# Layer norm, normalised linear attention and feed-forward block added to input

A Trainium2 kernel in raw Bass, and a series of changes to it. Each change is traced through the code, then its result is given.

The kernel handles 8 batches as two halves of 512 tokens each, with the first batch partly written out in `opening`, a `Fori` loop over the middle batches and the closing ones unrolled. Each half is normalised, transposed to channel-major form and split into high and low float32r parts, so that TensorE forms most products from three matmuls. TensorE runs the feed-forward and attention products into PSUM banks, ScalarE makes most of the high parts, VectorE makes most of the low parts and the statistics, and GpSimd takes further subtractions and adds. The sync queue loads `x_sb` and `y_sb`, moves transposed blocks and stores most of the result. Order between engines comes from named semaphores, many of whose counts grow with the half, tile or chunk.

## The inputs

The reference program's inputs, by name, type and shape:

~~~text
L0_attn_x: float32 [8, 1024, 256]
L0_attn_qkv_w: float32 [256, 768]
L0_attn_qkv_b: float32 [768]
L0_attn_proj_w: float32 [256, 256]
L0_attn_proj_b: float32 [256]
L0_ffn_W1: float32 [256, 1024]
L0_ffn_b1: float32 [1024]
L0_ffn_W2: float32 [1024, 256]
L0_ffn_b2: float32 [256]
~~~

## The kernel

This version passes the check below. Parts that the changes do not touch are left out, as marked.

~~~python
from contextlib import ExitStack
import numpy as np
import concourse.bass as bass
import concourse.mybir as mybir
F32, F32R = mybir.dt.float32, mybir.dt.float32r
ACT = mybir.ActivationFunctionType
ALU = mybir.AluOpType
AXIS = mybir.AxisListType
P = 128
BATCHES, TOKENS, C = 8, 1024, 256
HEADS = 16
D = C // HEADS
INTER = 1024
HALF = TOKENS // 2
TILES = HALF // P
PAIR = 2
PAIRS = TILES // PAIR
KC = C // P
JC = INTER // P
LN_EPS = 1e-5
NORM_EPS = 1e-12
RING = 4
PARTS = JC // 2
AHEAD = 2
BLOCK = 32
GROUPS = P // BLOCK
MOVES = GROUPS * GROUPS
def build(nc, x, qkv_w, qkv_b, proj_w, proj_b, w1, b1, w2, b2, out):
    x_halves = x.rearrange("b (u a p e) c -> (b u) p a (e c)", u=2, a=PAIRS, e=PAIR)
    x_tiles = x.rearrange("b (u t p) c -> (b u) p t c", u=2, t=TILES)
    out_tiles = out.rearrange("b (u t p) c -> (b u) p t c", u=2, t=TILES)
    x_blocked = x.rearrange("b (u f j) (q c) -> (b u) q j f c", u=2, j=BLOCK, q=GROUPS)
    out_blocked = out.rearrange("b (u f j) (q c) -> (b u) q j f c", u=2, j=BLOCK, q=GROUPS)
    ctx = ExitStack()
    with ctx:
        def sb(name, shape, dtype=F32):
            return ctx.enter_context(nc.sbuf_tensor(name, shape, dtype))
        def bank(name):
            return ctx.enter_context(nc.psum_tensor(name, [P, 512], F32))
        def sem(name):
            return ctx.enter_context(nc.semaphore(name))
        w1_hi, w1_lo = (sb(f"w1_{n}", [P, KC, INTER], F32R) for n in ("hi", "lo"))
        w2_hi, w2_lo = (sb(f"w2_{n}", [P, JC, KC, P], F32R) for n in ("hi", "lo"))
        wqk_hi, wqk_lo = (sb(f"wqk_{n}", [P, KC, 2 * C], F32R) for n in ("hi", "lo"))
# ... lines 45 to 110 left out
        kv_raw = kv_bank[:].rearrange("p (g w n) -> p g w n", g=KC, w=2)
        x_loaded = [sem(f"x_loaded{u}") for u in range(2)]
        x_first_loaded = sem("x_first_loaded")
        y_loaded = [sem(f"y_loaded{u}") for u in range(2)]
        w1_loaded = [sem(f"w1_loaded{part}") for part in range(PARTS)]
        w2_loaded = [sem(f"w2_loaded{n}") for n in range(3)]
        wqk_loaded, wvp_loaded = sem("wqk_loaded"), sem("wvp_loaded")
        rows_loaded, bias_o_loaded, bias_T_loaded = sem("rows_loaded"), sem("bias_o_loaded"), sem("bias_T_loaded")
        stored = [sem(f"stored{u}") for u in range(2)]
        const_set, ln_eps_set = sem("const_set"), sem("ln_eps_set")
        bias_out_ready, bias_T_ready = sem("bias_out_ready"), sem("bias_T_ready")
        second_raise_copied, w1_second_raised = sem("second_raise_copied"), sem("w1_second_raised")
        w1_raise_ready, qkv_raise_ready = sem("w1_raise_ready"), sem("qkv_raise_ready")
        qkv_rows_loaded = sem("qkv_rows_loaded")
        signs_set, warm_set, raise_rows_cleared = sem("signs_set"), sem("warm_set"), sem("raise_rows_cleared")
        w1_summed, w1_raised, w1_hi_ready, w1_ready = (sem(f"w1_{n}") for n in ("summed", "raised", "hi_ready", "lo_ready"))
        w1_first_hi_ready = sem("w1_first_hi_ready")
        wqk_raised, wqk_hi_ready, wqk_ready = (sem(f"wqk_{n}") for n in ("raised", "hi_ready", "lo_ready"))
        wv_raised = sem("wv_raised")
        w2_hi_ready, w2_ready = sem("w2_hi_ready"), sem("w2_ready")
        wvp_hi_ready, wvp_ready = sem("wvp_hi_ready"), sem("wvp_ready")
        ln_parts_done, ln_sums_done, ln_terms_done = (sem(f"ln_{n}_done") for n in ("parts", "sums", "terms"))
        ln_v_done, ln_y0_done, ln_e1_done, ln_e2_done, ln_rstd_done = (
            sem(f"ln_{n}_done") for n in ("v", "y0", "e1", "e2", "rstd"))
        ln_offset_done, xn_spread = sem("ln_offset_done"), sem("xn_spread")
        xn_done, xn_hi_done, xn_split_done = sem("xn_done"), sem("xn_hi_done"), sem("xn_split_done")
        xn_pair_spread = sem("xn_pair_spread")
        xT_pair_ready, xT_pair_hi_done, xT_pair_lo_done = (sem(f"xT_pair_{n}") for n in ("ready", "hi_done", "lo_done"))
        last_y_set = sem("last_y_set")
        x_transposed, x_moved, xT_ready = sem("x_transposed"), sem("x_moved"), sem("xT_ready")
        xT_hi_done, xT_lo_done = sem("xT_hi_done"), sem("xT_lo_done")
        qk_ready, qk_copied, qk_sq_done, qk_ss_done = (sem(f"qk_{n}") for n in ("ready", "copied", "sq_done", "ss_done"))
        qk_v_done, qk_y0_done, qk_e1_done, qk_e2_done, qk_rn_done = (
            sem(f"qk_{n}_done") for n in ("v", "y0", "e1", "e2", "rn"))
# ... lines 145 to 158 left out
        def wait(eng, semaphore, count):
            if not (isinstance(count, int) and count <= 0):
                eng.wait_ge(semaphore, count)
        def is_first(s):
            return isinstance(s, int) and s == 0
        def is_second(s):
            return isinstance(s, int) and s == 1
        def is_third(s):
            return isinstance(s, int) and s == 2
        def xn_of(s):
            return xn_first[:] if is_second(s) else y_sb[:, 0] if is_third(s) else xn[:]
        def by_tile(columns):
            return columns.rearrange("f (a p b) -> f a b p", a=PAIRS, b=PAIR)
        def in_pairs(columns):
            return columns.rearrange("f (a b p) -> f a b p", a=PAIRS, b=PAIR)
        def by_pair(tiles):
            return tiles.rearrange("p (a e) c -> p a (e c)", a=PAIRS)
        def by_block(rows):
            return rows.rearrange("p t c -> p (t c)").rearrange("p (f c) -> p f c", c=KC * BLOCK)
        def chunk_columns(j):
            return (slice(None), slice(None), slice(j * P, (j + 1) * P))
        def pair_tokens(a):
            return slice(a * PAIR * P, (a + 1) * PAIR * P)
        def part_columns(part):
            return (slice(None), slice(None), slice(part * 2 * P, (part + 1) * 2 * P))
        def by_chunk(columns):
            return columns.rearrange("p j (m k) -> p j k m", k=KC)
        def part_rows(part):
            return (slice(None), slice(part * 2, (part + 1) * 2))
        def all_batches(eng, opening, half, end, written_out=1):
            opening()
            half(0, 1, 1, False)
            end(0, False)
            with eng.Fori(1, BATCHES - written_out) as b:
                half(b, 2 * b, 0, False)
                half(b, 2 * b + 1, 1, False)
                end(b, False)
            for b in range(BATCHES - written_out, BATCHES):
                half(b, 2 * b, 0, b == BATCHES - 1)
                half(b, 2 * b + 1, 1, b == BATCHES - 1)
                end(b, b == BATCHES - 1)
        block = ctx.enter_context(nc.Block())
        @block.sync
        def _(sp):
            for n, loaded in enumerate((x_first_loaded, x_loaded[0])):
                sp.dma_start(x_sb[:, 0, 2 * n:2 * n + 2, :].rearrange("p e c -> p (e c)"), x_halves[0][:, n]).then_inc(loaded, 16)
            w1_by_chunk = w1.rearrange("(k p) n -> p k n", p=P)
            for part in range(PARTS):
                cols = part_columns(part)
                sp.dma_start(w1_raw[cols], w1_by_chunk[cols]).then_inc(w1_loaded[part], 16)
            w2_by_chunk = w2.rearrange("(j p) n -> p j n", p=P)
            sp.dma_start(w2_raw[:, 0:2], w2_by_chunk[:, 0:2]).then_inc(w2_loaded[0], 16)
            sp.dma_start(wqk_raw, qkv_w[:, 0:2 * C].rearrange("(k p) n -> p k n", p=P)).then_inc(wqk_loaded, 16)
            sp.dma_start(qkv_raise, qkv_b.partition_broadcast(P)).then_inc(qkv_rows_loaded, 16)
            sp.dma_start(qkv_first, qkv_w[0:1, :].rearrange("o n -> (o n)").partition_broadcast(P)).then_inc(qkv_rows_loaded, 16)
            sp.dma_start(w2_raw[:, 2:4], w2_by_chunk[:, 2:4]).then_inc(w2_loaded[1], 16)
            sp.dma_start(by_pair(x_sb[:, 1]), x_halves[1]).then_inc(x_loaded[1], 16)
            sp.dma_start(w2_raw[:, 4:JC], w2_by_chunk[:, 4:JC]).then_inc(w2_loaded[2], 16)
            def load_x(s, u):
                wait(sp, xn_spread if is_third(s) else xn_done, s - 1)
                if isinstance(s, int) and s == 2 * BATCHES - 1:
                    sp.dma_start(x_sb[:, u], x_tiles[s]).then_inc(x_loaded[u], 16)
                else:
                    sp.dma_start(by_pair(x_sb[:, u]), x_halves[s]).then_inc(x_loaded[u], 16)
            def load_y(b, u, last):
                wait(sp, stored[u], 16 * GROUPS * b)
                if last and u == 1:
                    sp.dma_start(y_sb[:, 1], x_tiles[2 * b + 1]).then_inc(y_loaded[1], 16)
                    return
                for q in range(GROUPS):
                    rows = slice(q * BLOCK, (q + 1) * BLOCK)
                    sp.dma_start(by_block(y_sb[rows, u]), x_blocked[2 * b + u][q]).then_inc(y_loaded[u], 16)
            def store_y(b, u):
                wait(sp, y_done, TILES * (2 * b + u + 1))
                for q in range(GROUPS):
                    rows = slice(q * BLOCK, (q + 1) * BLOCK)
                    sp.dma_start(out_blocked[2 * b + u][q], by_block(y_sb[rows, u])).then_inc(stored[u], 16)
            def move(blocks, to, moved):
                by_row = blocks.rearrange("p j k a c b -> p j (k a) (c b)")
                to_pairs = to.rearrange("f k (a n) -> f (k a) n", a=PAIRS)
                run = BLOCK * PAIR
                for g in range(GROUPS):
                    for j in range(GROUPS):
                        sp.dma_start(to_pairs[j * BLOCK:(j + 1) * BLOCK, :, g * run:(g + 1) * run],
                                     by_row[g * BLOCK:(g + 1) * BLOCK, j]).then_inc(moved, 16)
            def move_q(s, u):
                wait(sp, q_transposed, s + 1)
                if u == 0:
                    wait(sp, y_done, TILES * (s - 1))
                move(q_blocks, q_raw[u], q_moved)
            def move_x(s):
                wait(sp, x_transposed, s - 1)
                move(x_blocks, xT_raw[:], x_moved)
# ... lines 252 to 258 left out
            load_x(3, 1)
            def opening():
                load_x(4, 0)
                move_x(2)
                move_q(0, 0)
            def half(b, s, u, last):
                move_q(s, u)
                if not last:
# ... lines 267 to 269 left out
                if u == 0:
                    for stored_half in range(2):
                        store_y(b - 1, stored_half)
                if u == (0 if last else 1):
                    if isinstance(b, int) and b == 0:
                        sp.wait_ge(x_transposed, 1)
                        sp.wait_ge(xn_split_done, 3 * TILES)
                    for loaded_half in range(2):
                        load_y(b, loaded_half, last)
            def end(b, last):
                if not last:
                    return
                rows = out_tiles[2 * b + 1]
                sp.wait_ge(last_o_done, 1)
                sp.dma_start(rows[:, 0:2], y_sb[:, 1, 0:2, :]).then_inc(stored[1], 16)
                for t in range(2, TILES):
                    sp.wait_ge(last_o_done, t)
                    sp.dma_start(rows[:, t], y_sb[:, 1, t, :]).then_inc(stored[1], 16)
            all_batches(sp, opening, half, end, 3)
            sp.wait_ge(stored[0], 16 * GROUPS * BATCHES)
            sp.wait_ge(stored[1], 16 * (GROUPS * (BATCHES - 1) + 3))
        @block.gpsimd
        def _(pool):
            def split_xn(s, u):
                wait(pool, g_done, s - 1)
                wait(pool, xn_hi_done, s + 1)
                for t in range(TILES):
                    if t:
                        wait(pool, xn_split_done, TILES * s + t)
                    nc.gpsimd.tensor_tensor(xn_lo[:, u, t, :], xn_of(s)[:, t, :], xn_hi[:, u, t, :].bitcast(F32),
                                            ALU.subtract).then_inc(xn_split_done, 1)
            def add_last_bias(b):
                pool.wait_ge(y_loaded[1], 16 * (GROUPS * b + 1))
                nc.gpsimd.tensor_tensor(y_sb[:, 1], y_sb[:, 1],
                                        bias_out[:].unsqueeze(1).to_broadcast([P, TILES, C]),
                                        ALU.add).then_inc(last_y_set, 1)
            def add_rows(b, u):
                wait(pool, y_loaded[u], 16 * GROUPS * (b + 1))
                wait(pool, yT_spread, KC * (2 * b + u + 1))
                for t in range(TILES):
# ... lines 310 to 313 left out
            def w2_low(part):
                rows = part_rows(part)
                pool.wait_ge(w2_hi_ready, part + 1)
                nc.gpsimd.tensor_tensor(w2_lo[rows], by_chunk(w2_raw[rows]), w2_hi[rows].bitcast(F32),
                                        ALU.subtract).then_inc(w2_ready, 1)
            def less_first(cols):
                nc.gpsimd.tensor_tensor(qkv_raise[:, cols], qkv_raise[:, cols], qkv_first[:, cols],
                                        ALU.subtract).then_inc(qkv_raise_ready, 1)
# ... lines 322 to 335 left out
            for g in range(KC):
# ... lines 337 to 342 left out
                nc.gpsimd.affine_select(out=part, in_=part, compare_op=ALU.is_ge, fill=0.0, base=D - 1,
                                        pattern=[[D, heads_of_chunk], [0, D]],
                                        channel_multiplier=-1).then_inc(const_set, 1)
            def opening():
                second = part_columns(1)
                pool.wait_ge(second_raise_copied, 1)
                pool.wait_ge(w1_loaded[1], 16)
                pool.wait_ge(xn_spread, 1)
                nc.gpsimd.tensor_tensor(w1_raw[second], w1_raw[second],
                                        second_raise.unsqueeze(1).to_broadcast([P, KC, 2 * P]), ALU.add).then_inc(w1_second_raised, 1)
                pool.wait_ge(w1_ready, 4)
                w2_low(0)
                pool.wait_ge(qkv_rows_loaded, 32)
# ... lines 356 to 381 left out
                nc.gpsimd.tensor_tensor(proj_lo[:], proj_raw, proj_hi[:].bitcast(F32),
                                        ALU.subtract).then_inc(wvp_ready, 1)
            def half(b, s, u, last):
                if not last:
                    split_xn(s + 2, u)
                elif u == 0:
                    pool.wait_ge(bias_out_ready, 1)
                    add_last_bias(b)
            def end(b, last):
                if not last:
                    add_rows(b, 0)
                    add_rows(b, 1)
            all_batches(pool, opening, half, end)
        @block.scalar
        def _(act):
            def copy(to, what):
                return nc.scalar.activation(to, what, ACT.Copy)
            def ln_root(s):
                if isinstance(s, int):
                    wait(act, ln_terms_done, s + 1)
                    wait(act, ln_sums_done, s + 1)
                    nc.scalar.activation(ln_y0[:], ln_moments[:, :, 1], ACT.Abs_reciprocal_sqrt, bias=ln_eps[:]).then_inc(ln_y0_done, 1)
                    return
                wait(act, ln_v_done, s + 1)
                nc.scalar.activation(ln_y0[:], ln_v[:], ACT.Abs_reciprocal_sqrt).then_inc(ln_y0_done, 1)
            def normalise(s, u):
                wait(act, ln_offset_done, s)
                if is_third(s):
                    act.wait_ge(w1_ready, JC)
                elif isinstance(s, int) and s == 3:
                    act.wait_ge(xT_ready, KC)
# ... lines 413 to 423 left out
            def raise_first():
                act.wait_ge(xn_spread, 1)
                act.wait_ge(xT_pair_ready, KC)
                act.wait_ge(xT_ready, KC)
                nc.scalar.activation(xn[:, :, 0:1], xn[:, :, 0:1], ACT.Identity, bias=1.0).then_inc(xn_done, 1)
            def xn_high(s, u):
                wait(act, xn_done, s + 1)
                wait(act, g_done, s - 1)
                copy(xn_hi[:, u], xn_of(s)).then_inc(xn_hi_done, 1)
            def xT_high_pair(a, k):
                if a == 0:
                    act.wait_ge(xT_pair_ready, k + 1)
                else:
                    act.wait_ge(xT_ready, k + 1)
                to, transposed = xT_hi[:, 0, k, pair_tokens(a)], pair_banks[a][k][:, 0:PAIR * P]
                if k == 0:
                    done = nc.scalar.activation(to, transposed, ACT.Identity, bias=ident[:, 0:1])
                else:
                    done = copy(to, transposed)
                done.then_inc(xT_pair_hi_done if a == 0 else xT_hi_done, 1)
            def xT_high_first(s, u, k):
                wait(act, xT_ready, KC * s + k + 1)
                copy(xT_hi[:, u, k, :], first_banks[u][k][:]).then_inc(xT_hi_done, 1)
            def xT_high(s, u):
                wait(act, x_moved, 16 * MOVES * (s - 1))
                for k in range(KC):
                    copy(in_pairs(xT_hi[:, u, k, :]), by_tile(xT_raw[:, k, :])).then_inc(xT_hi_done, 1)
            def qk_out(s, u, t):
                wait(act, qk_ready, TILES * s + t + 1)
                wait(act, qk_ss_done, TILES * s + t - 1)
                nc.scalar.activation(qk_sq[:, t % 2, :], v_bank[t % 2][:], ACT.Square).then_inc(qk_sq_done, 1)
                if t == 0:
# ... lines 456 to 459 left out
                    elif is_second(s):
                        act.wait_ge(w2_ready, PARTS)
                copy(qk[u][:, t, :], v_bank[t % 2][:]).then_inc(qk_copied, 1)
            def qk_root(s):
                wait(act, qk_v_done, s + 1)
                nc.scalar.activation(qk_y0[:], qk_v[:], ACT.Abs_reciprocal_sqrt).then_inc(qk_y0_done, 1)
            def k_high(s, u):
                wait(act, k_done, s + 1)
                wait(act, g_done, s)
                copy(k_hi, qk[u][:, :, C:2 * C]).then_inc(k_hi_done, 1)
            def h_high(s, j):
                wait(act, h_ready, JC * s + j + 1)
                nc.scalar.activation(h_hi[:, j % RING, :], w_bank[j % 2][:], ACT.Relu).then_inc(h_done, 1)
            def qT_high(s, u):
                wait(act, q_moved, 16 * MOVES * (s + 1))
                for k in range(KC):
                    copy(in_pairs(qT_hi[:, u, k, :]), by_tile(q_raw[u][:, k, :])).then_inc(qT_hi_done, 1)
            def yT_out(b, u, k):
                if u == 0:
                    wait(act, y_ready, KC * b + k + 1)
                else:
                    wait(act, o_ready, 2 * KC * b + KC + k + 1)
                wait(act, yT_spread, KC * (2 * b + u - 2) + k + 1)
                nc.scalar.activation(by_tile(yT[u][:, k, :]), in_pairs(o_bank[k][:]), ACT.Identity,
                                     bias=bias_T[:, k:k + 1]).then_inc(yT_copied, 1)
            def g_high(b):
                wait(act, g_done, 2 * b + 2)
                for k in range(KC):
                    copy(g_hi[:, k, :], g_banks[k][:, 0:C]).then_inc(g_hi_done, 1)
            def m_high(b):
                wait(act, m_ready, b + 1)
                copy(m_hi[:], by_chunk(g_bank[:].rearrange("p (g n) -> p g n", g=KC))).then_inc(m_hi_done, 1)
            def w1_high(part):
                cols = part_columns(part)
                if part == 1:
                    act.wait_ge(w1_second_raised, 1)
                    raised_part = w1_raw[cols]
                else:
                    act.wait_ge(w1_raised, part - 1)
                    raised_part = w1_raw[cols]
                copy(w1_hi[cols], raised_part).then_inc(w1_hi_ready, 1)
            def w1_high_chunk(j, ready):
                act.wait_ge(w1_summed, 1)
                if j:
                    act.wait_ge(w1_ready, j)
                chunk = chunk_columns(j)
                copy(w1_hi[chunk], w1_sum[:].rearrange("p (k n) -> p k n", k=KC)[chunk]).then_inc(ready, 1)
            def w2_high(part):
                rows = part_rows(part)
                act.wait_ge(w2_loaded[min(part, 2)], 16)
                copy(w2_hi[rows], by_chunk(w2_raw[rows])).then_inc(w2_hi_ready, 1)
            for row, of_w1 in enumerate((b1.rearrange("(o n) -> o n", o=1), w1[0:1, :])):
                act.dma_start(raise_rows[raise_row + row:raise_row + row + 1, :], of_w1).then_inc(rows_loaded, 16)
            act.wait_ge(const_set, 2)
            nc.scalar.activation(unread[:], positive[:], ACT.Abs_reciprocal_sqrt)
            act.wait_ge(ln_eps_set, 1)
            act.wait_ge(const_set, 4)
            ln_root(0)
            act.wait_ge(w1_raise_ready, 1)
            copy(second_raise, w1_raise[1]).then_inc(second_raise_copied, 1)
            w1_high_chunk(0, w1_first_hi_ready)
            xT_high_pair(0, 0)
            xT_high_pair(0, 1)
            xT_high_pair(1, 0)
            xT_high_pair(1, 1)
            w1_high_chunk(1, w1_hi_ready)
            w1_high(1)
            w2_high(0)
            h_high(0, 0)
            raise_first()
            def opening():
                h_high(0, 1)
                h_high(0, 2)
                w1_high(2)
                w2_high(1)
                w1_high(3)
                h_high(0, 3)
                act.wait_ge(wqk_raised, 1)
                copy(wqk_hi[:], wqk_raw).then_inc(wqk_hi_ready, 1)
                h_high(0, 4)
                ln_root(1)
# ... lines 541 to 570 left out
                h_high(1, 2)
            def half(b, s, u, last):
                ahead = not (last and u == 1)
                if not is_second(s):
# ... lines 575 to 622 left out
                if not last and not is_second(s):
                    xT_high(s + 2, u)
            def end(b, last):
                if isinstance(b, int) and b == 0:
                    act.wait_ge(wvp_ready, 2)
                if not last:
                    yT_out(b, 1, 0)
                    yT_out(b, 1, 1)
                    if isinstance(b, int) and b == 0:
                        xT_high(3, 1)
                    return
                act.wait_ge(y_done, TILES * 2 * b + 1)
                for q in range(GROUPS):
                    rows = slice(q * BLOCK, (q + 1) * BLOCK)
                    act.dma_start(out_blocked[2 * b][q], by_block(y_sb[rows, 0])).then_inc(stored[0], 16)
            all_batches(act, opening, half, end)
        @block.vector
        def _(dve):
            def less(to, whole, high):
                return nc.vector.tensor_tensor(to, whole, high.bitcast(F32), ALU.subtract)
# ... lines 643 to 650 left out
            def variance(s, b, u):
                row_stats(s, b, u)
                moments(s)
            def row_stats(s, b, u):
# ... lines 655 to 657 left out
                else:
                    wait(dve, x_loaded[u], 16 * (b + 1))
                for t in range(TILES):
                    if first and t == TILES // 2:
                        wait(dve, x_loaded[0], 16)
                    done = nc.vector.bn_stats(ln_parts[:, t, :], x_sb[:, u, t, :])
                done.then_inc(ln_parts_done, 1)
            def moments(s):
                wait(dve, ln_parts_done, s + 1)
                if isinstance(s, int):
                    for t in range(TILES):
                        done = nc.vector.bn_aggr(ln_moments[:, t, :], ln_parts[:, t, :])
                        if t >= TILES - 2:
                            done.then_inc(ln_terms_done if t < TILES - 1 else ln_sums_done, 1)
                    wait(dve, ln_terms_done, s + 1)
                    wait(dve, ln_sums_done, s + 1)
# ... lines 674 to 688 left out
            def spread(s):
                wait(dve, xn_spread if is_second(s) else xn_done, s)
                refine(s, ln_v[:], ln_y0[:], ln_e[:], ln_rstd[:],
                      ln_y0_done, ln_e1_done, ln_e2_done, ln_rstd_done)
                nc.vector.scalar_tensor_tensor(ln_offset[:], ln_mean, -1.0, ln_rstd[:], ALU.mult,
                                               ALU.mult).then_inc(ln_offset_done, 1)
            def normalise_first():
                refine(0, ln_v[:], ln_y0[:], ln_e[:], ln_rstd[:],
                      ln_y0_done, ln_e1_done, ln_e2_done, ln_rstd_done)
                for a in range(PAIRS):
                    for t in range(a * PAIR, (a + 1) * PAIR):
                        done = nc.vector.tensor_scalar(xn[:, t, :], x_sb[:, 0, t, :], ln_mean[:, t:t + 1],
                                                       ln_rstd[:, t:t + 1], ALU.subtract, ALU.mult)
                    done.then_inc(xn_pair_spread if a == 0 else xn_spread, 1)
            def raised(weights, by):
                return nc.vector.tensor_tensor(weights, weights, by.unsqueeze(1).to_broadcast(list(weights.shape)), ALU.add)
            def raise_w1(part):
                dve.wait_ge(w1_raise_ready, part)
                dve.wait_ge(w1_loaded[part], 16)
                raised(w1_raw[part_columns(part)], w1_raise[part]).then_inc(w1_raised, 1)
            def w1_low(part):
                cols = part_columns(part)
                dve.wait_ge(w1_hi_ready, part + 1)
                less(w1_lo[cols], w1_raw[cols], w1_hi[cols]).then_inc(w1_ready, 2)
            def w1_low_chunk(j):
                cols = chunk_columns(j)
                dve.wait_ge(w1_first_hi_ready if j == 0 else w1_hi_ready, 1)
                less(w1_lo[cols], w1_sum[:].rearrange("p (k n) -> p k n", k=KC)[cols], w1_hi[cols]).then_inc(w1_ready, 1)
            def transpose_blocks(to, token_major, done):
                for a in range(PAIRS):
                    pair = token_major[:, a * PAIR:(a + 1) * PAIR, :].rearrange("p b (k j c) -> p b k j c", k=KC, c=BLOCK)
                    last = nc.vector.transpose(to[:, :, :, a].rearrange("p j k c b -> p b k j c"), pair)
                last.then_inc(done, 1)
            def transpose_x(s):
                wait(dve, xn_done, s + 1)
                wait(dve, x_moved, 16 * MOVES * (s - 2))
                transpose_blocks(x_blocks, xn_of(s), x_transposed)
            def transpose_q(s, u):
                wait(dve, q_done, s + 1)
                wait(dve, q_moved, 16 * MOVES * s)
                transpose_blocks(q_blocks, qk[u][:, :, 0:C], q_transposed)
            def xT_low_pair(a, k):
                dve.wait_ge(xT_pair_hi_done if a == 0 else xT_hi_done, k + 1)
                to, high = (t[:, 0, k, pair_tokens(a)] for t in (xT_lo, xT_hi))
                transposed = pair_banks[a][k][:, 0:PAIR * P]
                if k == 0:
                    done = nc.vector.scalar_tensor_tensor(to, transposed, ident[:, 0:1], high.bitcast(F32), ALU.add, ALU.subtract)
                else:
                    done = less(to, transposed, high)
                done.then_inc(xT_pair_lo_done if a == 0 else xT_lo_done, 1)
            def xT_low_first(s, u, k):
                wait(dve, xT_hi_done, KC * s + k + 1)
                less(xT_lo[:, u, k, :], first_banks[u][k][:], xT_hi[:, u, k, :]).then_inc(xT_lo_done, 1)
            def xT_low(s, u):
                for k in range(KC):
                    wait(dve, xT_hi_done, KC * s + k + 1)
                    less(in_pairs(xT_lo[:, u, k, :]), by_tile(xT_raw[:, k, :]), in_pairs(xT_hi[:, u, k, :])).then_inc(xT_lo_done, 1)
            def sum_squares(s, t):
                wait(dve, qk_sq_done, TILES * s + t + 1)
                nc.vector.tensor_reduce(qk_v[:, t, :], qk_sq[:, t % 2, :].rearrange("p (h d) -> p h d", d=D),
                                        AXIS.X, ALU.add).then_inc(qk_ss_done, 1)
            def bound(s):
                wait(dve, qk_ss_done, TILES * (s + 1))
                nc.vector.tensor_scalar(qk_v[:], qk_v[:], NORM_EPS * NORM_EPS, None, ALU.max).then_inc(qk_v_done, 1)
            def norms(s):
                wait(dve, qk_v_done, s + 1)
                refine(s, qk_v[:], qk_y0[:], qk_e[:], qk_rn[:],
                      qk_y0_done, qk_e1_done, qk_e2_done, qk_rn_done)
                wait(dve, qk_copied, TILES * (s + 1))
            def divide(n, u, done):
                part = qk[u][:, :, n * C:(n + 1) * C].rearrange("p t (h d) -> p t h d", d=D)
                by = qk_rn[:, :, n * HEADS:(n + 1) * HEADS].unsqueeze(3).to_broadcast([P, TILES, HEADS, D])
                nc.vector.tensor_tensor(part, part, by, ALU.mult).then_inc(done, 1)
            def k_low(s, u):
                wait(dve, k_hi_done, s + 1)
                less(k_lo, qk[u][:, :, C:2 * C], k_hi).then_inc(k_lo_done, 1)
            def qT_low(s, u):
                wait(dve, qT_hi_done, KC * (s + 1))
                to, high = (t[:, u].rearrange("f k (a b p) -> f (k a) b p", a=PAIRS, b=PAIR) for t in (qT_lo, qT_hi))
                less(to, q_raw[u].rearrange("f k (a p b) -> f (k a) b p", a=PAIRS, b=PAIR), high).then_inc(qT_lo_done, 1)
            def h_low(s, j):
                r = j % RING
                wait(dve, h_done, JC * s + j + 1)
                nc.vector.scalar_tensor_tensor(h_lo[:, r, :], w_bank[j % 2][:], 0.0, h_hi[:, r, :].bitcast(F32),
                                               ALU.max, ALU.subtract).then_inc(h_lo_done, 1)
# ... lines 774 to 792 left out
            def m_low(b):
                wait(dve, m_hi_done, b + 1)
                less(m_lo[:], by_chunk(g_bank[:].rearrange("p (g n) -> p g n", g=KC)), m_hi[:]).then_inc(m_lo_done, 1)
            def add_attention(b, k, last):
                wait(dve, o_ready, (2 * b * KC) + k + 1)
                wait(dve, yT_copied, KC * 2 * b + k + 1)
                to = by_tile(yT[0][:, k, :])
                nc.vector.tensor_tensor(to, in_pairs((last_banks if last else v_bank)[k][:]), to, ALU.add).then_inc(yT_added, 1)
            def spread_y(b, u, k):
                if u == 0:
# ... lines 803 to 807 left out
                rows = y_rows[:, u].rearrange("p t c -> p (t c)").rearrange("p (f c k) -> p k f c", c=BLOCK, k=KC)
                nc.vector.transpose(rows[:, k], yT[u][:, k, :].rearrange("p (f j) -> p f j", j=BLOCK)).then_inc(yT_spread, 1)
            def add_rows(b):
                dve.wait_ge(y_loaded[0], 16 * GROUPS * (b + 1))
                dve.wait_ge(yT_spread, KC * (2 * b + 1))
                nc.vector.tensor_tensor(y_sb[:, 0], y_sb[:, 0], y_rows[:, 0], ALU.add).then_inc(y_done, 1)
            def add_last(b):
                dve.wait_ge(last_y_set, 1)
                for n, (begin, stop, bank_of) in enumerate(((0, 2, o_bank[0]), (2, 3, o_bank[1]), (3, 4, v_bank[0]))):
                    dve.wait_ge(o_ready, 2 * KC * b + KC + n + 1)
                    tiles = y_sb[:, 1, begin:stop, :].rearrange("p t (m k) -> p t m k", k=KC)
                    by_channel = bank_of[:, 0:(stop - begin) * C].rearrange("p (t k m) -> p t m k", k=KC, m=P)
                    nc.vector.tensor_tensor(tiles, by_channel, tiles, ALU.add).then_inc(last_o_done, 1)
            nc.vector.memset(warm, 0.0).then_inc(warm_set, 1)
            nc.vector.memset(raise_rows[0:raise_row], 0.0).then_inc(raise_rows_cleared, 1)
            variance(0, 0, 0)
            normalise_first()
            dve.wait_ge(const_set, 4)
            w1_low_chunk(0)
            xT_low_pair(0, 0)
            xT_low_pair(0, 1)
            xT_low_pair(1, 0)
            xT_low_pair(1, 1)
            w1_low_chunk(1)
            w1_low(1)
            h_low(0, 0)
            def opening():
                h_low(0, 1)
                raise_w1(2)
                raise_w1(3)
                h_low(0, 2)
                w1_low(2)
                dve.wait_ge(qkv_raise_ready, 1)
                dve.wait_ge(wqk_loaded, 16)
# ... lines 842 to 881 left out
                divide(1, 1, k_done)
            def half(b, s, u, last):
                ahead = not (last and u == 1)
                if not is_second(s):
# ... lines 886 to 942 left out
                else:
                    qT_low(s, u)
            def end(b, last):
                if last:
                    for k in range(KC):
                        add_attention(b, k, last)
                        spread_y(b, 0, k)
                else:
                    for k in range(KC):
                        add_attention(b, k, last)
                    for k in range(KC):
                        spread_y(b, 0, k)
                if last:
                    add_rows(b)
                    add_last(b)
                    return
                for k in range(KC):
                    spread_y(b, 1, k)
            all_batches(dve, opening, half, end)
        @block.tensor
        def _(pe):
            def product(to, left, right, first=True, last=True, shared=False):
                nc.tensor.matmul(to, left[0], right[0], start=first, stop=False, skip_group_check=shared)
                nc.tensor.matmul(to, left[0], right[1], start=False, stop=False, skip_group_check=shared)
                return nc.tensor.matmul(to, left[1], right[0], start=False, stop=last, skip_group_check=shared)
            def tile(t):
                return slice(t * P, (t + 1) * P)
            def raise_by(to, first):
                return nc.tensor.matmul(to, raise_signs[0:raise_row + 2], raise_rows[:, first:first + to.shape[1]], start=True, stop=True)
            def raise_first_part():
# ... lines 973 to 978 left out
                for k in range(KC):
                    done = nc.tensor.matmul(sums[k], ident[:], w1_raw[:, k, 0:2 * P],
                                            start=False, stop=k == KC - 1, skip_group_check=True)
                done.then_inc(w1_summed, 1)
            def transpose_pair(a):
                pe.wait_ge(xn_pair_spread if a == 0 else xn_spread, 1)
                for k in range(KC):
                    for e in range(PAIR):
                        done = nc.tensor.transpose(pair_banks[a][k][:, tile(e)], xn[:, a * PAIR + e, k * P:(k + 1) * P],
                                                   ident[:])
                    done.then_inc(xT_pair_ready if a == 0 else xT_ready, 1)
            def transpose_x(s, u):
                wait(pe, xn_done, s + 1)
                for k in range(KC):
                    for t in range(TILES):
                        done = nc.tensor.transpose(first_banks[u][k][:, tile(t)], xn_of(s)[:, t, k * P:(k + 1) * P],
                                                   ident[:])
                    done.then_inc(xT_ready, 1)
# ... lines 997 to 1010 left out
            def ffn_up(s, u, j):
                if is_first(s):
                    wait(pe, w1_ready, j + 1)
                wait(pe, h_lo_done, JC * s + j - 1)
                for k in range(KC):
                    done = product(w_bank[j % 2][:],
                                   (w1_hi[:, k, tile(j)], w1_lo[:, k, tile(j)]),
                                   (xT_hi[:, u, k, :], xT_lo[:, u, k, :]), k == 0, k == KC - 1)
                done.then_inc(h_ready, 1)
            def ffn_up_first():
                def part(k, a, weights, of, first=False, last=False):
                    return nc.tensor.matmul(w_bank[0][:, pair_tokens(a)], weights[:, k, tile(0)], of[:, 0, k, pair_tokens(a)],
                                            start=first, stop=last, skip_group_check=True)
                pe.wait_ge(w1_first_hi_ready, 1)
                for k in range(KC):
                    pe.wait_ge(xT_pair_hi_done, k + 1)
                    part(k, 0, w1_hi, xT_hi, first=k == 0)
                pe.wait_ge(w1_ready, 1)
                for k in range(KC):
                    part(k, 0, w1_lo, xT_hi)
                for k in range(KC):
                    pe.wait_ge(xT_pair_lo_done, k + 1)
                    part(k, 0, w1_hi, xT_lo)
                for k in range(KC):
                    pe.wait_ge(xT_hi_done, k + 1)
                    part(k, 1, w1_hi, xT_hi)
                for k in range(KC):
                    part(k, 1, w1_lo, xT_hi)
                for k in range(KC):
                    pe.wait_ge(xT_lo_done, k + 1)
                    done = part(k, 1, w1_hi, xT_lo, last=k == KC - 1)
                done.then_inc(h_ready, 1)
            def chunks(columns):
                return columns.rearrange("p k m -> p (k m)")
            def ffn_down(s, batch, u, j, last=False):
                if is_first(s):
                    wait(pe, w2_ready, j // 2 + 1)
                wait(pe, h_lo_done, JC * s + j + 1)
                r = j % RING
                if last and u == 1:
# ... lines 1051 to 1097 left out
            def project(b):
                wait(pe, kv_done, b + 1)
                for g in range(KC):
                    done = product(g_bank[:, g * C:(g + 1) * C], (kv_hi[:, g, :], kv_lo[:, g, :]),
                                   (proj_hi[:, g, :], proj_lo[:, g, :]))
                done.then_inc(m_ready, 1)
# ... lines 1104 to 1121 left out
            def keep_warm(count):
                for _ in range(count):
                    nc.tensor.matmul(w_bank[0][:, 0:P], warm, warm, start=True, stop=True)
# ... lines 1125 to 1136 left out
            raise_by(w1_raise[3], 6 * P).then_inc(w1_raise_ready, 1)
            def opening():
                for j in range(JC):
                    if j + AHEAD < JC:
# ... lines 1141 to 1156 left out
                    if j == 7:
                        query_key(1, 1, 3)
                        gather(0, 0, 0)
            def half(b, s, u, last):
                ahead = not (last and u == 1)
                for j in range(JC):
# ... lines 1163 to 1184 left out
                    if j == (6 if ahead else 4) and u == 1:
                        project(b)
            def end(b, last):
                if last:
                    attend_last(b)
                    return
                wait(pe, qk_copied, TILES * (2 * b + 3))
                attend(b, 0, v_bank)
                attend(b, 1, o_bank)
            all_batches(pe, opening, half, end)
INPUTS = {"L0_attn_x": "x", "L0_attn_qkv_w": "qkv_w", "L0_attn_qkv_b": "qkv_b", "L0_attn_proj_w": "proj_w",
          "L0_attn_proj_b": "proj_b", "L0_ffn_W1": "w1", "L0_ffn_b1": "b1", "L0_ffn_W2": "w2", "L0_ffn_b2": "b2"}
def kernel(**inputs):
# ... lines 1198 to 1201 left out
    for name, short in INPUTS.items():
        arrays[short] = np.ascontiguousarray(inputs[name])
        tensors[short] = nc.dram_tensor(short, arrays[short].shape, mybir.dt.from_np(arrays[short].dtype),
                                        kind="ExternalInput").ap()
    tensors["out"] = nc.dram_tensor("out", arrays["x"].shape, F32, kind="ExternalOutput").ap()
# ... lines 1207 to 1209 left out
~~~

## The check

Each version is built for the chip and then run in the instruction-level simulator with its race detector on. The run must end, and the outputs must be finite and agree with the reference within bounds. A version can fail by a data race (a PSUM bank conflict among them), a semaphore race, a deadlock, NaN or inf, wrong values, a read of memory that it has not written, or a refusal by the build. The simulator fills memory that was never written with NaN and refuses most reads of bytes that still belong to an earlier tile.

## Change 1, to the kernel above

~~~diff
--- before.py
+++ after.py
@@ -27,8 +27,7 @@
 MOVES = GROUPS * GROUPS
 def build(nc, x, qkv_w, qkv_b, proj_w, proj_b, w1, b1, w2, b2, out):
     x_halves = x.rearrange("b (u a p e) c -> (b u) p a (e c)", u=2, a=PAIRS, e=PAIR)
-    x_tiles = x.rearrange("b (u t p) c -> (b u) p t c", u=2, t=TILES)
-    out_tiles = out.rearrange("b (u t p) c -> (b u) p t c", u=2, t=TILES)
+    out_halves = out.rearrange("b (u a p e) c -> (b u) p a (e c)", u=2, a=PAIRS, e=PAIR)
     x_blocked = x.rearrange("b (u f j) (q c) -> (b u) q j f c", u=2, j=BLOCK, q=GROUPS)
     out_blocked = out.rearrange("b (u f j) (q c) -> (b u) q j f c", u=2, j=BLOCK, q=GROUPS)
     ctx = ExitStack()
@@ -216,14 +215,11 @@
             sp.dma_start(w2_raw[:, 4:JC], w2_by_chunk[:, 4:JC]).then_inc(w2_loaded[2], 16)
             def load_x(s, u):
                 wait(sp, xn_spread if is_third(s) else xn_done, s - 1)
-                if isinstance(s, int) and s == 2 * BATCHES - 1:
-                    sp.dma_start(x_sb[:, u], x_tiles[s]).then_inc(x_loaded[u], 16)
-                else:
-                    sp.dma_start(by_pair(x_sb[:, u]), x_halves[s]).then_inc(x_loaded[u], 16)
+                sp.dma_start(by_pair(x_sb[:, u]), x_halves[s]).then_inc(x_loaded[u], 16)
             def load_y(b, u, last):
                 wait(sp, stored[u], 16 * GROUPS * b)
                 if last and u == 1:
-                    sp.dma_start(y_sb[:, 1], x_tiles[2 * b + 1]).then_inc(y_loaded[1], 16)
+                    sp.dma_start(by_pair(y_sb[:, 1]), x_halves[2 * b + 1]).then_inc(y_loaded[1], 16)
                     return
                 for q in range(GROUPS):
                     rows = slice(q * BLOCK, (q + 1) * BLOCK)
@@ -279,13 +275,13 @@
             def end(b, last):
                 if not last:
                     return
-                rows = out_tiles[2 * b + 1]
+                rows = out_halves[2 * b + 1]
                 sp.wait_ge(last_o_done, 1)
-                sp.dma_start(rows[:, 0:2], y_sb[:, 1, 0:2, :]).then_inc(stored[1], 16)
-                for t in range(2, TILES):
-                    sp.wait_ge(last_o_done, t)
-                    sp.dma_start(rows[:, t], y_sb[:, 1, t, :]).then_inc(stored[1], 16)
-            all_batches(sp, opening, half, end, 3)
+                sp.dma_start(rows[:, 0], y_sb[:, 1, 0:2, :].rearrange("p e c -> p (e c)")).then_inc(stored[1], 16)
+                for e in range(PAIR):
+                    sp.wait_ge(last_o_done, 2 + e)
+                    sp.dma_start(rows[:, 1, e * C:(e + 1) * C], y_sb[:, 1, 2 + e, :]).then_inc(stored[1], 16)
+            all_batches(sp, opening, half, end, 2)
             sp.wait_ge(stored[0], 16 * GROUPS * BATCHES)
             sp.wait_ge(stored[1], 16 * (GROUPS * (BATCHES - 1) + 3))
         @block.gpsimd
@@ -500,8 +496,6 @@
                 copy(w1_hi[cols], raised_part).then_inc(w1_hi_ready, 1)
             def w1_high_chunk(j, ready):
                 act.wait_ge(w1_summed, 1)
-                if j:
-                    act.wait_ge(w1_ready, j)
                 chunk = chunk_columns(j)
                 copy(w1_hi[chunk], w1_sum[:].rearrange("p (k n) -> p k n", k=KC)[chunk]).then_inc(ready, 1)
             def w2_high(part):
~~~

The change loads and stores the final half through paired-token views, writes out two closing batches instead of three on the sync queue, and drops the `w1_ready` wait from `w1_high_chunk`. Two things are to be checked: whether ScalarE's read of `w1_sum` in `w1_high_chunk(1, ...)` is ordered against VectorE's in `w1_low_chunk(0)`, and whether `x_sb`, `y_sb` and `out_halves` agree on the final half's tokens.

`w1_high_chunk(1, w1_hi_ready)` on ScalarE reads `w1_sum` and now waits only for `w1_summed` at 1, a count that was reached before chunk 0 was copied. `w1_low_chunk(0)` on VectorE reads `w1_sum` after `w1_first_hi_ready` and reports only through `w1_ready`. Between its two copies ScalarE runs four `xT_high_pair` calls. Their counts come from transposes that wait for `xn_pair_spread` and `xn_spread`, which VectorE raises in `normalise_first`, ahead of `w1_low_chunk(0)`.

So no wait orders the two reads. TensorE writes `w1_sum`, so it lies in PSUM, and its 512 fp32 columns make up one 2 KiB bank on all 128 partitions. The Trainium skill's PSUM page states that two engines on one bank and quadrant collide even when both read and their columns differ.

For the final half, `x_halves` and `out_halves` both put token 256a+2p+e at partition p, tile 2a+e, and three stores raise `stored[1]`. That place holds; the unordered reads of the `w1_sum` bank remain a race.

Verdict: it fails with a data race.

Result: the version failed with a data race.

~~~text
PsumBankConflict: PSUM bank conflict (core 0): Activation READ(v_bank0) and the earlier DVE READ(v_bank0) both use PSUM bank 2, partitions 0-31, and nothing orders them: the earlier instruction is DVE instruction #19 and engine Activation is only synchronized with DVE instructions through #18. Two engines may not access one 2048-byte PSUM bank within the same 32-partition quadrant at the same time, reads included and whether or not their bytes overlap (here partitions 0-127 on DVE and 0-127 on Activation): the bank is one single-ported RAM per partition and the hardware does not arbitrate. On trn2 the NEFF runs to completion and NRT reports TRAINIUM_NC_ERROR_TYPE_PSUM_COLLISION (NRT_EXEC_COMPLETED_WITH_ERR, code 1004), a colliding read can return corrupted data and a colliding Activation or DVE write is mostly dropped; measured for every pairing of a PE write, an Activation read or write and a DVE read or write in one block, clean across quadrants and across banks. Order the two with a semaphore wait, or put them on different banks. (neuron-cc's scheduler fences such pairs, in a pass concourse does not run; Tile serializes the accesses to each PSUM bank.)
[cut]
~~~

## Change 2, to the kernel above

~~~diff
--- before.py
+++ after.py
@@ -27,8 +27,7 @@
 MOVES = GROUPS * GROUPS
 def build(nc, x, qkv_w, qkv_b, proj_w, proj_b, w1, b1, w2, b2, out):
     x_halves = x.rearrange("b (u a p e) c -> (b u) p a (e c)", u=2, a=PAIRS, e=PAIR)
-    x_tiles = x.rearrange("b (u t p) c -> (b u) p t c", u=2, t=TILES)
-    out_tiles = out.rearrange("b (u t p) c -> (b u) p t c", u=2, t=TILES)
+    out_halves = out.rearrange("b (u a p e) c -> (b u) p a (e c)", u=2, a=PAIRS, e=PAIR)
     x_blocked = x.rearrange("b (u f j) (q c) -> (b u) q j f c", u=2, j=BLOCK, q=GROUPS)
     out_blocked = out.rearrange("b (u f j) (q c) -> (b u) q j f c", u=2, j=BLOCK, q=GROUPS)
     ctx = ExitStack()
@@ -216,14 +215,11 @@
             sp.dma_start(w2_raw[:, 4:JC], w2_by_chunk[:, 4:JC]).then_inc(w2_loaded[2], 16)
             def load_x(s, u):
                 wait(sp, xn_spread if is_third(s) else xn_done, s - 1)
-                if isinstance(s, int) and s == 2 * BATCHES - 1:
-                    sp.dma_start(x_sb[:, u], x_tiles[s]).then_inc(x_loaded[u], 16)
-                else:
-                    sp.dma_start(by_pair(x_sb[:, u]), x_halves[s]).then_inc(x_loaded[u], 16)
+                sp.dma_start(by_pair(x_sb[:, u]), x_halves[s]).then_inc(x_loaded[u], 16)
             def load_y(b, u, last):
                 wait(sp, stored[u], 16 * GROUPS * b)
                 if last and u == 1:
-                    sp.dma_start(y_sb[:, 1], x_tiles[2 * b + 1]).then_inc(y_loaded[1], 16)
+                    sp.dma_start(by_pair(y_sb[:, 1]), x_halves[2 * b + 1]).then_inc(y_loaded[1], 16)
                     return
                 for q in range(GROUPS):
                     rows = slice(q * BLOCK, (q + 1) * BLOCK)
@@ -279,13 +275,13 @@
             def end(b, last):
                 if not last:
                     return
-                rows = out_tiles[2 * b + 1]
+                rows = out_halves[2 * b + 1]
                 sp.wait_ge(last_o_done, 1)
-                sp.dma_start(rows[:, 0:2], y_sb[:, 1, 0:2, :]).then_inc(stored[1], 16)
-                for t in range(2, TILES):
-                    sp.wait_ge(last_o_done, t)
-                    sp.dma_start(rows[:, t], y_sb[:, 1, t, :]).then_inc(stored[1], 16)
-            all_batches(sp, opening, half, end, 3)
+                sp.dma_start(rows[:, 0], y_sb[:, 1, 0:2, :].rearrange("p e c -> p (e c)")).then_inc(stored[1], 16)
+                for e in range(PAIR):
+                    sp.wait_ge(last_o_done, 2 + e)
+                    sp.dma_start(rows[:, 1, e * C:(e + 1) * C], y_sb[:, 1, 2 + e, :]).then_inc(stored[1], 16)
+            all_batches(sp, opening, half, end, 2)
             sp.wait_ge(stored[0], 16 * GROUPS * BATCHES)
             sp.wait_ge(stored[1], 16 * (GROUPS * (BATCHES - 1) + 3))
         @block.gpsimd
@@ -1025,17 +1021,16 @@
                 for k in range(KC):
                     pe.wait_ge(xT_pair_hi_done, k + 1)
                     part(k, 0, w1_hi, xT_hi, first=k == 0)
-                pe.wait_ge(w1_ready, 1)
-                for k in range(KC):
-                    part(k, 0, w1_lo, xT_hi)
                 for k in range(KC):
                     pe.wait_ge(xT_pair_lo_done, k + 1)
                     part(k, 0, w1_hi, xT_lo)
                 for k in range(KC):
                     pe.wait_ge(xT_hi_done, k + 1)
                     part(k, 1, w1_hi, xT_hi)
-                for k in range(KC):
-                    part(k, 1, w1_lo, xT_hi)
+                pe.wait_ge(w1_ready, 1)
+                for a in range(PAIRS):
+                    for k in range(KC):
+                        part(k, a, w1_lo, xT_hi)
                 for k in range(KC):
                     pe.wait_ge(xT_lo_done, k + 1)
                     done = part(k, 1, w1_hi, xT_lo, last=k == KC - 1)
~~~

The change moves the final half to paired-token views, writes out two closing sync batches instead of three, and issues both pairs' `w1_lo` products together later in `ffn_up_first`. Two things are to be checked: whether `x_sb`, `y_sb` and `out_halves` place each token of the final half alike, and whether every reordered `part` accumulates into `w_bank[0]` only after its operands are written.

`x_halves` places token 256a+2p+e of a half at partition p, tile 2a+e, through `by_pair`, for both `x_sb` and `y_sb[:, 1]`. `add_last` adds partition by partition and tile by tile. The stores send tiles 0 and 1 to `rows[:, 0]` and tile 2+e to columns `e * C:(e + 1) * C` of `rows[:, 1]`, the same rule in `out_halves`. They wait for `last_o_done` at 1, 2 and 3, and three stores give the three increments that the closing `stored[1]` wait counts. The token places agree. `load_x` no longer tests `s` for the final half, and `last` is true only in the final batch, which is still written out, so two closing batches are enough.

In `ffn_up_first`, `xT_pair_lo_done` at k+1 covers pair 0 of `xT_lo`, `xT_hi_done` at k+1 covers pair 1 of `xT_hi`, and `w1_ready` at 1 still stands ahead of all four `w1_lo` products. Pair 0 of `xT_hi` was awaited at the top.

The matmul with `first=k == 0` is still the first issued. By the Trainium skill's PSUM page it clears the whole bank's written bits, so pair 1's first product overwrites and the later ones add. All twelve products arrive once.

Verdict: it passes the check.

Result: the version passed the check.

## Change 3, to the kernel above

~~~diff
--- before.py
+++ after.py
@@ -223,7 +223,7 @@
             def load_y(b, u, last):
                 wait(sp, stored[u], 16 * GROUPS * b)
                 if last and u == 1:
-                    sp.dma_start(y_sb[:, 1], x_tiles[2 * b + 1]).then_inc(y_loaded[1], 16)
+                    sp.dma_start(by_pair(y_sb[:, 1]), x_halves[2 * b + 1]).then_inc(y_loaded[1], 16)
                     return
                 for q in range(GROUPS):
                     rows = slice(q * BLOCK, (q + 1) * BLOCK)
~~~

The change makes `load_y` fill `y_sb[:, 1]` for the final half from `x_halves` through `by_pair` instead of from `x_tiles`. Two things are to be checked: whether each row of `y_sb[:, 1]` holds the same token as the attention result added in `add_last` and the `out_tiles` row it is stored to, and whether the load still raises `y_loaded[1]` to the count `add_last_bias` awaits.

`load_y` now fills `y_sb[:, 1]` from `x_halves`, so partition p of tile t = 2a+e holds the input of token 256a+2p+e of the half. For s = 15, `load_x` still reads `x_tiles[s]`, which puts token 128t+p there, and `end` stores `y_sb[:, 1]` through `out_tiles`, which writes that place to token 128t+p.

The two rules agree only where 256a+2p+e equals 128(2a+e)+p, that is p = 127e. Within each pair these are partition 0 of the even tile and partition 127 of the odd one, four rows of 512. `add_last` adds in place and moves no row, so the other 508 tokens of batch 7's upper half are written with another token's input as their residual.

The count holds: batches 0 to 6 give `y_loaded[1]` four increments of 16 each, and the single load brings it to 16 × 29, which is the `16 * (GROUPS * b + 1)` of `add_last_bias` at b = 7. The load is awaited properly, and it delivers the wrong rows.

Verdict: it gives wrong values.

Result: the version gave wrong values.

~~~text
output 0 (8, 1024, 256): relative error 1.590e-01 (under 2e-2 is asked for); farthest at (7, 686, 152): 3.8794193267822266 for -2.610147714614868
~~~

## Change 4, on top of change 2

~~~diff
--- before.py
+++ after.py
@@ -123,7 +123,6 @@
         qkv_rows_loaded = sem("qkv_rows_loaded")
         signs_set, warm_set, raise_rows_cleared = sem("signs_set"), sem("warm_set"), sem("raise_rows_cleared")
         w1_summed, w1_raised, w1_hi_ready, w1_ready = (sem(f"w1_{n}") for n in ("summed", "raised", "hi_ready", "lo_ready"))
-        w1_first_hi_ready = sem("w1_first_hi_ready")
         wqk_raised, wqk_hi_ready, wqk_ready = (sem(f"wqk_{n}") for n in ("raised", "hi_ready", "lo_ready"))
         wv_raised = sem("wv_raised")
         w2_hi_ready, w2_ready = sem("w2_hi_ready"), sem("w2_ready")
@@ -487,19 +486,16 @@
                 copy(m_hi[:], by_chunk(g_bank[:].rearrange("p (g n) -> p g n", g=KC))).then_inc(m_hi_done, 1)
             def w1_high(part):
                 cols = part_columns(part)
-                if part == 1:
+                if part == 0:
+                    act.wait_ge(w1_summed, 1)
+                    raised_part = w1_sum[:].rearrange("p (k n) -> p k n", k=KC)
+                elif part == 1:
                     act.wait_ge(w1_second_raised, 1)
                     raised_part = w1_raw[cols]
                 else:
                     act.wait_ge(w1_raised, part - 1)
                     raised_part = w1_raw[cols]
                 copy(w1_hi[cols], raised_part).then_inc(w1_hi_ready, 1)
-            def w1_high_chunk(j, ready):
-                act.wait_ge(w1_summed, 1)
-                if j:
-                    act.wait_ge(w1_ready, j)
-                chunk = chunk_columns(j)
-                copy(w1_hi[chunk], w1_sum[:].rearrange("p (k n) -> p k n", k=KC)[chunk]).then_inc(ready, 1)
             def w2_high(part):
                 rows = part_rows(part)
                 act.wait_ge(w2_loaded[min(part, 2)], 16)
@@ -513,12 +509,11 @@
             ln_root(0)
             act.wait_ge(w1_raise_ready, 1)
             copy(second_raise, w1_raise[1]).then_inc(second_raise_copied, 1)
-            w1_high_chunk(0, w1_first_hi_ready)
+            w1_high(0)
             xT_high_pair(0, 0)
             xT_high_pair(0, 1)
             xT_high_pair(1, 0)
             xT_high_pair(1, 1)
-            w1_high_chunk(1, w1_hi_ready)
             w1_high(1)
             w2_high(0)
             h_high(0, 0)
@@ -708,7 +703,7 @@
                 less(w1_lo[cols], w1_raw[cols], w1_hi[cols]).then_inc(w1_ready, 2)
             def w1_low_chunk(j):
                 cols = chunk_columns(j)
-                dve.wait_ge(w1_first_hi_ready if j == 0 else w1_hi_ready, 1)
+                dve.wait_ge(w1_hi_ready, 1)
                 less(w1_lo[cols], w1_sum[:].rearrange("p (k n) -> p k n", k=KC)[cols], w1_hi[cols]).then_inc(w1_ready, 1)
             def transpose_blocks(to, token_major, done):
                 for a in range(PAIRS):
@@ -1017,7 +1012,7 @@
                 def part(k, a, weights, of, first=False, last=False):
                     return nc.tensor.matmul(w_bank[0][:, pair_tokens(a)], weights[:, k, tile(0)], of[:, 0, k, pair_tokens(a)],
                                             start=first, stop=last, skip_group_check=True)
-                pe.wait_ge(w1_first_hi_ready, 1)
+                pe.wait_ge(w1_hi_ready, 1)
                 for k in range(KC):
                     pe.wait_ge(xT_pair_hi_done, k + 1)
                     part(k, 0, w1_hi, xT_hi, first=k == 0)
~~~

The change replaces the two `w1_high_chunk` copies with one `w1_high(0)` over both chunks, removes `w1_first_hi_ready`, and points its waiters at `w1_hi_ready`. Two things are to be checked: whether each `w1_hi_ready` count in `w1_low_chunk`, `w1_low` and `ffn_up_first` implies that the `w1_hi` columns read are written, and whether ScalarE and VectorE reads of `w1_sum` stay ordered.

`w1_high(0)` copies all 256 columns per k of `w1_sum` into `w1_hi[part_columns(0)]` and raises `w1_hi_ready` to 1. Both `w1_low_chunk` calls wait for 1, and so does `ffn_up_first`, which reads `tile(0)`, columns 0:128. Count 1 therefore covers chunk 0 and chunk 1 alike.

`w1_high(1)`, `w1_high(2)` and `w1_high(3)` raise the count to 2, 3 and 4. The Trainium skill's PSUM page calls ScalarE's queue strict FIFO, so `part + 1` in `w1_low` still means that the copy of that part is done. `w1_high(0)` stands where the chunk 0 copy stood and waits only for `w1_summed`, so no new circle of waits arises.

On `w1_sum`, ScalarE's one read is the copy inside `w1_high(0)`. VectorE's reads in `w1_low_chunk(0)` and `w1_low_chunk(1)` both come after the increment attached to that copy. The later calls of `w1_high` read `w1_raw`, so ScalarE does not return to that bank for this sum, and the dropped `w1_ready` wait has nothing left to order.

Verdict: it passes the check.

Result: the version passed the check.

## Change 5, to the kernel above

~~~diff
--- before.py
+++ after.py
@@ -712,7 +712,7 @@
                 less(w1_lo[cols], w1_raw[cols], w1_hi[cols]).then_inc(w1_ready, 2)
             def w1_low_chunk(j):
                 cols = chunk_columns(j)
-                dve.wait_ge(w1_first_hi_ready if j == 0 else w1_hi_ready, 1)
+                dve.wait_ge(w1_hi_ready, 1)
                 less(w1_lo[cols], w1_sum[:].rearrange("p (k n) -> p k n", k=KC)[cols], w1_hi[cols]).then_inc(w1_ready, 1)
             def transpose_blocks(to, token_major, done):
                 for a in range(PAIRS):
~~~

The change makes `w1_low_chunk` wait on `w1_hi_ready` for both chunks, where chunk 0 formerly waited on `w1_first_hi_ready`. Two things are to be checked: whether `w1_hi_ready` can reach 1 without the `w1_ready` increment that `w1_low_chunk(0)` itself makes, and whether that count implies that the chunk 0 columns of `w1_hi` are written before they are read.

`w1_hi_ready` is raised first by `w1_high_chunk(1, w1_hi_ready)`; its other raisers, the `w1_high` calls, follow on ScalarE's queue. With j = 1 that chunk call runs `act.wait_ge(w1_ready, j)`, so it needs `w1_ready` at 1. The first raiser of `w1_ready` is `w1_low_chunk(0)` on VectorE; `w1_low_chunk(1)` and every `w1_low` come later on the same queue.

`w1_low_chunk(0)` now waits for `w1_hi_ready` at 1. ScalarE holds `w1_hi_ready` at 0 until `w1_ready` is 1, and VectorE holds `w1_ready` at 0 until `w1_hi_ready` is 1. The circle closes with both counts at 0. TensorE joins it in `ffn_up_first` at `pe.wait_ge(w1_ready, 1)`.

The data side is in order: `w1_high_chunk(0, w1_first_hi_ready)` stands ahead of the chunk 1 copy on ScalarE, so a count of 1 would follow the write of the chunk 0 columns. That count is never reached, and VectorE, ScalarE and TensorE all stay parked.

Verdict: it deadlocks.

Result: the version deadlocked.

~~~text
DeadlockException: Deadlock detected!
simulate(): machine quiescent with 50 timeline(s) still parked — deadlock:
  core 0 I-1380: parked on SemWait { wait: SyncWait { sync_type: semaphore, id: 133, ant_name: Some("w1_hi_ready"), wait_mode: sem_ge_imm, wait_value: Some(1), wait_reg: None }, receive_overhead_ns: 7 }
  core 0 I-1382: parked on DeviceAcquire { device: Engine { engine: DVE, component: WAIT_STAGE }, role: OTHER, parts: DeviceParts { mask: 65535, mode: 0 } }
  core 0 I-1384: parked on DeviceAcquire { device: Engine { engine: DVE, component: WAIT_STAGE }, role: OTHER, parts: DeviceParts { mask: 65535, mode: 0 } }
  core 0 I-1386: parked on DeviceAcquire { device: Engine { engine: DVE, component: WAIT_STAGE }, role: OTHER, parts: DeviceParts { mask: 65535, mode: 0 } }
[cut]
~~~

## Change 6, on top of change 2

~~~diff
--- before.py
+++ after.py
@@ -819,9 +819,9 @@
             variance(0, 0, 0)
             normalise_first()
             dve.wait_ge(const_set, 4)
-            w1_low_chunk(0)
             xT_low_pair(0, 0)
             xT_low_pair(0, 1)
+            w1_low_chunk(0)
             xT_low_pair(1, 0)
             xT_low_pair(1, 1)
             w1_low_chunk(1)
@@ -1017,20 +1017,21 @@
                 def part(k, a, weights, of, first=False, last=False):
                     return nc.tensor.matmul(w_bank[0][:, pair_tokens(a)], weights[:, k, tile(0)], of[:, 0, k, pair_tokens(a)],
                                             start=first, stop=last, skip_group_check=True)
-                pe.wait_ge(w1_first_hi_ready, 1)
+                pe.wait_ge(w1_hi_ready, 1)
                 for k in range(KC):
                     pe.wait_ge(xT_pair_hi_done, k + 1)
                     part(k, 0, w1_hi, xT_hi, first=k == 0)
+                pe.wait_ge(w1_ready, 1)
+                for k in range(KC):
+                    part(k, 0, w1_lo, xT_hi)
                 for k in range(KC):
                     pe.wait_ge(xT_pair_lo_done, k + 1)
                     part(k, 0, w1_hi, xT_lo)
                 for k in range(KC):
                     pe.wait_ge(xT_hi_done, k + 1)
                     part(k, 1, w1_hi, xT_hi)
-                pe.wait_ge(w1_ready, 1)
-                for a in range(PAIRS):
-                    for k in range(KC):
-                        part(k, a, w1_lo, xT_hi)
+                for k in range(KC):
+                    part(k, 1, w1_lo, xT_hi)
                 for k in range(KC):
                     pe.wait_ge(xT_lo_done, k + 1)
                     done = part(k, 1, w1_hi, xT_lo, last=k == KC - 1)
~~~

The change moves `w1_low_chunk(0)` after the first two `xT_low_pair` calls, restores the earlier product order in `ffn_up_first`, and makes its opening wait `w1_hi_ready`. Two things are to be checked: whether `w1_hi_ready` can reach 1 with no work that follows that wait on TensorE, and whether `w1_low_chunk(0)` can raise `w1_ready` from its new place without waiting on `w1_high_chunk(1, w1_hi_ready)`.

`w1_hi_ready` reaches 1 through `w1_high_chunk(1, w1_hi_ready)`, which waits for `w1_summed` and for `w1_ready` at 1. Ahead of it on ScalarE stand `w1_high_chunk(0, w1_first_hi_ready)` and four `xT_high_pair` calls. In the version it starts from, `ffn_up_first` already waits for `w1_first_hi_ready`, `xT_hi_done` and `w1_ready`, so the TensorE transposes and sums behind these counts already stand ahead of it. The opening wait therefore asks for nothing that TensorE issues after it.

`w1_low_chunk(0)` now follows `xT_low_pair(0, 0)` and `xT_low_pair(0, 1)`, which need `xT_pair_hi_done` at 1 and 2. ScalarE raises both in `xT_high_pair(0, 0)` and `xT_high_pair(0, 1)`, before it reaches the chunk 1 copy. The chunk call itself still waits for `w1_first_hi_ready`, because j is 0, and then raises `w1_ready` to 1.

The order is a chain: chunk 0 copy, pair 0 copies, `w1_low_chunk(0)`, chunk 1 copy, matmuls. ScalarE's second read of `w1_sum` still follows VectorE's first, and each `w1_lo` product still follows `w1_ready`.

Verdict: it passes the check.

Result: the version passed the check.

## Change 7, on top of change 6

~~~diff
--- before.py
+++ after.py
@@ -1017,7 +1017,7 @@
                 def part(k, a, weights, of, first=False, last=False):
                     return nc.tensor.matmul(w_bank[0][:, pair_tokens(a)], weights[:, k, tile(0)], of[:, 0, k, pair_tokens(a)],
                                             start=first, stop=last, skip_group_check=True)
-                pe.wait_ge(w1_hi_ready, 1)
+                pe.wait_ge(w1_first_hi_ready, 1)
                 for k in range(KC):
                     pe.wait_ge(xT_pair_hi_done, k + 1)
                     part(k, 0, w1_hi, xT_hi, first=k == 0)
~~~

The change makes the opening wait of `ffn_up_first` use `w1_first_hi_ready` in place of `w1_hi_ready`. Two things are to be checked: whether `w1_first_hi_ready` at 1 implies that all `w1_hi` columns read through `tile(0)` are written, and whether the copy in `w1_high_chunk(1, w1_hi_ready)`, which may now run beside those matmuls, touches only `w1_hi` columns and banks that they do not use.

`w1_high_chunk(0, w1_first_hi_ready)` writes `w1_hi[chunk_columns(0)]`, which is columns 0:128 for both values of k, and its increment is attached to that copy. Every `part` in `ffn_up_first` reads `weights[:, k, tile(0)]`, again columns 0:128. A count of 1 therefore covers all the `w1_hi` that these matmuls read; the `w1_lo` products still wait for `w1_ready` at 1, which `w1_low_chunk(0)` raises after the same first copy.

The chunk 1 copy writes `w1_hi` columns 128:256, which `tile(0)` does not touch. It reads `w1_sum`, while the matmuls write `w_bank[0]`.

The two are different banks. `ffn_up_first` never waits for `w1_low_chunk(1)`, which raises `w1_ready` to 2, yet that call still reads `w1_sum` on VectorE. The passing version it starts from already lets matmuls write `w_bank[0]` beside that read, which one shared bank would make a collision. ScalarE's chunk 1 read of `w1_sum` stays behind `w1_low_chunk(0)` by its own `w1_ready` wait, and `w1_low_chunk(1)` follows it by `w1_hi_ready`, so the reads of that bank do not overlap.

Verdict: it passes the check.

Result: the version passed the check.
